# A change to a kernel

A Trainium2 kernel in raw Bass. Each change is traced through the code before it is run; then its result is given, and at the end why.

## The inputs

From the reference program:

~~~python
kernel_name = 'mk_lm_tower_d1_tok_ids1024_r4_413bc0'
~~~

The reference program's inputs, by name, type and shape:

~~~text
x: int32 [8, 512]
L0_tok_embed_table: float32 [500, 256]
L0_tok_conv_w: float32 [256, 1, 31]
L0_tok_conv_b: float32 [256]
L0_attn_w_qkv: float32 [256, 3072]
L0_attn_w_out: float32 [1024, 256]
L0_attn_b_out: float32 [256]
L0_ffn_router_w: float32 [8, 256]
L0_ffn_w1: float32 [256, 3072]
L0_ffn_w2: float32 [3072, 256]
~~~

## The kernel

This version passes the check below. Parts that the changes do not touch are left out, as marked.

~~~python
from contextlib import ExitStack
import concourse.bass as bass
from concourse import mybir
F32 = mybir.dt.float32
F32R = mybir.dt.float32r
BF16 = mybir.dt.bfloat16
I32 = mybir.dt.int32
U32 = mybir.dt.uint32
ALU = mybir.AluOpType
ACT = mybir.ActivationFunctionType
AX = mybir.AxisListType.X
P = 128
BATCHES, SEQ, DIM = 8, 512, 256
TOKENS = BATCHES * SEQ
TAPS = 31
PAD = TAPS // 2
HEADS, DH = 16, 64
INNER = HEADS * DH
SCALE = DH ** -0.5
EPS = 1e-5
BLK = 32
CG = P // BLK
NBLK = SEQ // BLK
GROUPS = DIM // CG
SETS = GROUPS // 4
WIN = 2 * BLK
PITCH = 64
KC = DIM // P
TT = SEQ // P
PAIRS = INNER // P
COLS = P // TT
EXPERTS = 8
NARROW_W, MAXW = 256, 512
# ... lines 34 to 39 left out
ROW = DIM + 2
# ... lines 41 to 43 left out
SLOTS = 8
TOTAL_W = sum(WIDTHS)
class Batch:
    def __init__(self, n, par, half):
        self.n, self.par, self.half = n, par, half
    def nth(self, per, k):
        return self.n * per + k
    def is_first(self, count):
        return isinstance(self.n, int) and self.n < count
class Dispatch:
    def __init__(self, sbuf, sem):
        self.filler = sbuf("filler", [P, ROW])
        self.count = sbuf("count", [P, EXPERTS])
        self.count_i = sbuf("count_i", [P, EXPERTS], I32)
        self.tiles = sbuf("tiles", [P, EXPERTS])
        self.upto = sbuf("upto", [P, EXPERTS, EXPERTS])
        self.end = sbuf("end", [P, EXPERTS])
        self.end_i = sbuf("end_i", [P, EXPERTS], I32)
        self.tile_no = sbuf("tile_no", [1, TABLE])
        self.expert_of = sbuf("expert_of", [1, TABLE], I32)
        self.row_of = sbuf("row_of", [1, TABLE], I32)
        self.apart = sbuf("apart", [1, TABLE], I32)
        self.consts, self.filler_ready, self.ends_ready, self.filled, self.chain, self.ready = (sem(n) for n in (
            "table_consts", "filler_ready", "ends_ready", "filled", "table_chain", "table_ready"))
def wait_apart(engine, sem, value, passed):
    engine.wait_ge(sem, value)
    engine.sem_inc(passed, 1)
def unless_none(fn):
    def part(b, *args):
        if b is not None:
            fn(b, *args)
    return part
def on_all(vector):
    return vector.partition_broadcast(P)
def tower(nc, x, embeddings, conv_w, conv_b, w_qkv, w_out, b_out, router_w, w1, w2, out):
    top = ExitStack()
    with top:
        bank = [top.enter_context(nc.psum_tensor(f"bank{i}", [P, 512], F32)) for i in range(8)]
        def sem(name):
            return top.enter_context(nc.semaphore(name))
        def sbuf(stack, name, shape, dt=F32):
            return stack.enter_context(nc.sbuf_tensor(name, shape, dt))
        taps_d = nc.dram_tensor("taps_d", [DIM + 1, PITCH], F32).ap()
        h_d = nc.dram_tensor("h_d", [TOKENS, DIM], F32).ap()
        queue_d = nc.dram_tensor("queue_d", [FILLER_ROW + P, ROW], F32).ap()
        ident = sbuf(top, "ident", [P, P])
        base = sbuf(top, "base", [P, EXPERTS])
        base0 = sbuf(top, "base0", [P, EXPERTS])
        store = sbuf(top, "store", [P, 3, TOTAL_W])
        table = Dispatch(lambda *args: sbuf(top, *args), sem)
        w1_first = sbuf(top, "w1_first", [P, 2, EXPERTS * MAXW], F32R)
        wqk_hi, wqk_lo = (w1_first[:, n].rearrange("p (k n) -> p k n", k=KC) for n in range(2))
        with ExitStack() as early:
            second_half = sbuf(early, "second_half", [P, 2 * EXPERTS * MAXW])[:]
# ... lines 98 to 120 stand in the diff
    rows = second_half.rearrange("p (i c) -> p i c", c=DIM)
    turned = sbuf("turned", [P, 4, 4, NBLK + 1, BATCHES])
    taps = sbuf("taps", [P, KC, TAPS])
    padded = sbuf("padded", [P, KC, PITCH])
    zeros = sbuf("zeros", [1, PITCH])
    windows = sbuf("windows", [P, GROUPS, WIN])
    banded = sbuf("banded", [P, 2, 16, CG, WIN])
    same_ch = sbuf("same_ch", [P, CG])
    head_rows = sbuf("head_rows", [P, 1])
    tail_rows = sbuf("tail_rows", [P, 1])
# ... lines 131 to 137 stand in the diff
    windows_in = [sem(f"windows_in{q}") for q in range(4)]
    padded_zero, padded_ready, ident_zero, ident_ready, masks_ready = (sem(n) for n in (
        "padded_zero", "padded_ready", "ident_zero", "ident_ready", "masks_ready"))
    rows_turned, turned_ready, banded_ready, conv_done, conv_added = (sem(n) for n in (
        "rows_turned", "turned_ready", "banded_ready", "conv_done", "conv_added"))
    wqk_hi_ready, wqk_lo_ready, wv_turned, wv_copied = (sem(n) for n in (
        "wqk_hi_ready", "wqk_lo_ready", "wv_turned", "wv_copied"))
    def load_windows(eng, q):
        width = 16 * PITCH
        src = bass.AP(taps_d.tensor, 16 * q * PITCH, [[1, BLK], [GROUPS * PITCH, CG], [1, width]])
        eng.dma_start(windows[:, 16 * q:16 * q + 16, :].rearrange("p g w -> p (g w)"), src
                      ).then_inc(windows_in[q], 16)
    with nc.Block() as block:
        @block.sync
        def _(sp):
            sp.dma_start(ids[:], x).then_inc(ids_in, 16)
            sp.dma_start(taps[:], conv_w.rearrange("(p a) o k -> p a (o k)", a=KC)).then_inc(taps_in, 16)
            sp.wait_ge(zeros_ready, 1)
            sp.dma_start(taps_d[DIM:DIM + 1, :], zeros[:]).then_inc(taps_out, 16)
            sp.wait_ge(padded_ready, 1)
            sp.dma_start(taps_d[0:DIM, :].rearrange("(p a) j -> p a j", a=KC), padded[:]).then_inc(taps_out, 16)
# ... lines 159 to 165 stand in the diff
            sp.dma_start(wqk[:], w_qkv.rearrange("(k p) n -> p k n", p=P)[:, :, 0:2 * INNER]).then_inc(wqk_in, 16)
            sp.dma_start(wo[:], w_out.rearrange("(a p) n -> p a n", p=P)).then_inc(wo_in, 16)
            sp.dma_start(bo_all[:], on_all(b_out)).then_inc(wo_in, 16)
# ... lines 169 to 175 stand in the diff
            pool.wait_ge(ident_zero, 1)
            nc.gpsimd.affine_select(out=ident[:], in_=ident[:], compare_op=ALU.not_equal, fill=1.0, base=0,
                                    pattern=[[-1, P]], channel_multiplier=1).then_inc(ident_ready, 1)
            pool.wait_ge(ids_in, 16)
            for i in range(BLK):
                pool.indirect_dma_start(out=rows[:, BLK - 1 - i, :], out_offset=None, in_=embeddings,
                                        in_offset=bass.IndirectOffsetOnAxis(ap=ids[:, i:i + 1].bitcast(U32), axis=0)
                                        ).then_inc(gathered, 16)
            for k in range(KC):
                pool.wait_ge(wqk_hi_ready, k + 1)
                nc.gpsimd.tensor_tensor(wqk_lo[:, k], wqk[:, k], wqk_hi[:, k].bitcast(F32), ALU.subtract
                                        ).then_inc(wqk_lo_ready, 1)
        @block.scalar
        def _(act):
            act.wait_ge(taps_out, 32)
            load_windows(act, 2)
            load_windows(act, 3)
            def make_banded(q):
                act.wait_ge(windows_in[q], 16)
                if q >= 2:
                    act.wait_ge(conv_done, 4 * (q - 1))
                for c in range(CG):
                    last = nc.scalar.activation(banded[:, q % 2, :, c, :], windows[:, 16 * q:16 * q + 16, :],
                                                ACT.Copy, scale=same_ch[:, c:c + 1])
                last.then_inc(banded_ready, 1)
            act.wait_ge(masks_ready, 3)
            make_banded(0)
            make_banded(1)
            act.wait_ge(wqk_in, 16)
            for k in range(KC):
                nc.scalar.activation(wqk_hi[:, k], wqk[:, k], ACT.Copy).then_inc(wqk_hi_ready, 1)
            make_banded(2)
            make_banded(3)
        @block.vector
        def _(dve):
            nc.vector.memset(padded[:], 0.0).then_inc(padded_zero, 1)
            nc.vector.memset(zeros[:], 0.0).then_inc(zeros_ready, 1)
            dve.wait_ge(padded_zero, 1)
            dve.wait_ge(taps_in, 16)
            nc.vector.tensor_copy(padded[:, :, PITCH - TAPS:PITCH], taps[:, :, ::-1]).then_inc(padded_ready, 1)
            dve.wait_ge(ident_ready, 1)
            nc.vector.tensor_reduce(same_ch[:], ident[:].rearrange("p (i c) -> p c i", c=CG), AX, ALU.add
                                    ).then_inc(masks_ready, 1)
            nc.vector.tensor_reduce(tail_rows[:], ident[:, P - CG * PAD:P], AX, ALU.add).then_inc(masks_ready, 1)
            nc.vector.tensor_reduce(head_rows[:], ident[:, 0:P - CG * PAD], AX, ALU.add).then_inc(masks_ready, 1)
            dve.wait_ge(masks_ready, 3)
            def take_turned(s):
                dve.wait_ge(rows_turned, s + 1)
                src = bank[s % 4][:].rearrange("p (g s b) -> p g s b", g=4, s=NBLK)
                dst = turned[:, s % 4]
                nc.vector.tensor_copy(dst[:, :, 1:NBLK], src[:, :, 1:NBLK])
                nc.vector.tensor_scalar(dst[:, :, 0], src[:, :, 0], head_rows[:, 0:1], None, ALU.mult)
                nc.vector.tensor_scalar(dst[:, :, NBLK], src[:, :, 0], tail_rows[:, 0:1], None, ALU.mult
                                        ).then_inc(turned_ready, 1)
            def add_bias(s):
# ... lines 231 to 233 left out
                src = bank[4 + s % 4][:].rearrange("p (g c o) -> p g c o", g=4, c=CG)
                dst = h[:].rearrange("p o (c g) -> p g c o", c=CG)[:, 4 * s:4 * s + 4]
                bias = cb_all[:].rearrange("p (c g) -> p g c", c=CG)[:, 4 * s:4 * s + 4].unsqueeze(3
                    ).to_broadcast([P, 4, CG, BLK])
                nc.vector.tensor_tensor(dst, src, bias, ALU.add).then_inc(conv_added, 1)
            for n in range(4):
                dve.wait_ge(wv_turned, n + 1)
                nc.vector.tensor_copy(wv_t[:, 2 * n:2 * n + 2, :],
                                      bank[n][:].rearrange("p (a k) -> p a k", a=2)).then_inc(wv_copied, 1)
            take_turned(0)
            take_turned(1)
            for s in range(SETS):
                if s + 2 < SETS:
                    take_turned(s + 2)
                add_bias(s)
        @block.tensor
        def _(pe):
            def turn(s):
                if s >= 4:
                    pe.wait_ge(turned_ready, s - 3)
                else:
                    pe.wait_ge(wv_copied, s + 1)
                for g in range(4):
                    last = nc.tensor.transpose(bank[s % 4][:, P * g:P * g + P],
                                               rows.rearrange("p i (c g) -> p g (i c)", c=CG)[:, 4 * s + g],
                                               ident[:])
                last.then_inc(rows_turned, 1)
            def conv(s):
                pe.wait_ge(turned_ready, s + 1)
                pe.wait_ge(banded_ready, s // 4 + 1)
                if s >= 4:
                    pe.wait_ge(conv_added, s - 3)
                for g in range(4):
                    o = bank[4 + s % 4][:, P * g:P * g + P]
                    cols = turned[:, s % 4, g].rearrange("p s b -> p (s b)")
                    m = banded[:, (s // 4) % 2, 4 * (s % 4) + g]
                    nc.tensor.matmul(o, cols[:, 0:P], m[:, :, BLK:WIN], start=True, stop=False)
                    last = nc.tensor.matmul(o, cols[:, BATCHES:BATCHES + P], m[:, :, 0:BLK],
                                            start=False, stop=True)
                last.then_inc(conv_done, 1)
            pe.wait_ge(ident_ready, 1)
            pe.wait_ge(wv_in, 16)
            for n in range(4):
                for a in range(2):
                    for k in range(KC):
                        last = nc.tensor.transpose(bank[n][:, 256 * a + P * k:256 * a + P * k + P],
                                                   wv[:, k, P * (2 * n + a):P * (2 * n + a) + P], ident[:])
                last.then_inc(wv_turned, 1)
            pe.wait_ge(gathered, 16 * BLK)
            turn(0)
            turn(1)
            for s in range(SETS):
                if s + 2 < SETS:
                    turn(s + 2)
                conv(s)
def raw_piece(weights, n):
    w1, w2 = weights
    if n < KC:
        return w1.rearrange("(k p) n -> k p n", p=P)[n]
# ... lines 293 to 301 stand in the diff
        own = NARROW * NARROW_W
        return [(r[:, 0:own].rearrange("p (e w) -> p e w", w=NARROW_W),
                 dst[:, 0:NARROW * MAXW].rearrange("p (e w) -> p e w", w=MAXW)[:, :, 0:NARROW_W]),
                (r[:, own:], dst[:, NARROW * MAXW:])]
    r = r.rearrange("p (c n) -> p c n", n=DIM)
    if n == KC:
        return [(r[:, 0:8].rearrange("p (e c) n -> p e (c n)", c=2),
# ... lines 309 to 320 stand in the diff
    xt_lo = sbuf("xt_lo", [P, 2, KC, SEQ], F32R)
    q = second_half.rearrange("p (b t n) -> p b t n", b=2, t=TT)
    q_max = sbuf("q_max", [P, 2, 8])
    q_sum = sbuf("q_sum", [P, 2, 8])
    q_inv = sbuf("q_inv", [P, 2, 2 * TT, 8])
    k_negmax = sbuf("k_negmax", [P, PAIRS])
    k_exps = sbuf("k_exps", [P, 2, SEQ])
    k_sum = sbuf("k_sum", [P, 2, PAIRS])
    k_inv = sbuf("k_inv", [P, PAIRS])
    k = sbuf("k", [P, TT, INNER])
    context = sbuf("context", [P, PAIRS, P])
    g = sbuf("g", [P, PAIRS, DIM])
    m_hi = sbuf("m_hi", [P, KC, DIM], F32R)
    m_lo = sbuf("m_lo", [P, KC, DIM], F32R)
    stats = sbuf("stats", [P, TT, 6])
    mean_var = sbuf("mean_var", [P, TT, 2])
    var_eps = sbuf("var_eps", [P, TT])
    rstd = sbuf("rstd", [P, TT])
    minus_half = sbuf("minus_half", [P, TT])
    stats2 = sbuf("stats2", [P, TT, 6])
    mean_var2 = sbuf("mean_var2", [P, TT, 2])
    var_eps2 = sbuf("var_eps2", [P, TT])
    rstd2 = sbuf("rstd2", [P, TT])
    x2_t = sbuf("x2_t", [P, KC, SEQ])
    logits_t = x2_t[:, 0, 0:P]
    row = sbuf("row", [P, TT, TOPK, ROW])
    rw = xn[0:EXPERTS, 0]
    rw_t = sbuf("rw_t", [P, KC, COLS])
    prob = sbuf("prob", [P, TT, EXPERTS])
    best = sbuf("best", [P, TT, 8])
    best_at = sbuf("best_at", [P, TT, 8], U32)
    best_atf = sbuf("best_atf", [P, TOPK, TT])
    top_sum = sbuf("top_sum", [P, TT])
    which = sbuf("which", [P, TOPK * TT, EXPERTS])
    counted = sbuf("counted", [P, TT * EXPERTS], BF16)
    place = sbuf("place", [P, TT, EXPERTS])
    placed = sbuf("placed", [P, TOPK * TT, EXPERTS])
    slotf = sbuf("slotf", [P, TOPK * TT])
    slot = sbuf("slot", [P, TOPK * TT], U32)
    before = sbuf("before", [P, P], BF16)
# ... lines 361 to 367 stand in the diff
    ln_chain, stats_ready, var_ready, rstd_ready, xn_ready = (
        sem(n) for n in ("ln_chain", "stats_ready", "var_ready", "rstd_ready", "xn_ready"))
    res_ready, qk_psum, xt_hi_ready, xt_lo_ready, q_chain = (
        sem(n) for n in ("res_ready", "qk_psum", "xt_hi_ready", "xt_lo_ready", "q_chain"))
    q_shifted, q_exp_ready, q_inv_ready, q_ready, k_max_ready = (
        sem(n) for n in ("q_shifted", "q_exp_ready", "q_inv_ready", "q_ready", "k_max_ready"))
    k_exp_ready, k_psum, k_ready, tail_chain, tail_psum = (
        sem(n) for n in ("k_exp_ready", "k_psum", "k_ready", "tail_chain", "tail_psum"))
    ctx_ready, g_ready, m_hi_ready, m_lo_ready, res_added = (
        sem(n) for n in ("ctx_ready", "g_ready", "m_hi_ready", "m_lo_ready", "res_added"))
    stats2_ready, var2_ready, rstd2_ready, row_ready, x2t_ready = (
        sem(n) for n in ("stats2_ready", "var2_ready", "rstd2_ready", "row_ready", "x2t_ready"))
    prob_exp_ready, counted_ready, rank_psum, slots_ready, queued = (
        sem(n) for n in ("prob_exp_ready", "counted_ready", "rank_psum", "slots_ready", "queued"))
    route_chain, logits_psum, logits_ready, dve_passed, pool_passed = (
        sem(n) for n in ("route_chain", "logits_psum", "logits_ready", "dve_passed", "pool_passed"))
    QK_USES, Q_UNITS, TAIL_USES = 2 + 2 * TT + PAIRS, 2 * TT, 12
    LN_LINKS, Q_LINKS, TAIL_LINKS, BEST_LINKS, ROUTE_LINKS = 1, 2 * Q_UNITS, 2, 6, 15
    def qk_bank(use):
        return bank[use % 3]
    def k_bank(c):
        return bank[3 + c % 2]
    def tail_bank(use):
        return bank[5 + use % 3]
    def steps(engine, step):
        b = [Batch(n, n % 2, n // 2) for n in range(BATCHES)]
        step(None, None, b[0], None)
        step(b[0], None, b[1], None)
        step(b[1], b[0], b[2], None)
        with engine.Fori(1, BATCHES // 2) as i:
            even, odd = Batch(i * 2, 0, i), Batch(i * 2 + 1, 1, i)
            step(even, Batch(i * 2 - 1, 1, i - 1), odd, Batch(i * 2 - 2, 0, i - 1))
            step(odd, even, Batch(i * 2 + 2, 0, i + 1), Batch(i * 2 - 1, 1, i - 1))
        step(None, b[BATCHES - 1], None, b[BATCHES - 2])
        step(None, None, None, b[BATCHES - 1])
    with nc.Block() as block:
        @block.sync
        def _(sp):
# ... lines 406 to 429 stand in the diff
                store_h2(prev)
            steps(sp, step)
            sp.wait_ge(w1_lo_ready, 1)
            sp.dma_start(raw_place(store, 3), raw_piece((w1, w2), 3)).then_inc(raw_in[3], 16)
            sp.wait_ge(table.filler_ready, 1)
            sp.dma_start(out[TOKENS:TOKENS + P, :], table.filler[:, 0:DIM]).then_inc(table.filled, 16)
            sp.dma_start(queue_d[FILLER_ROW:FILLER_ROW + P, :], table.filler[:]).then_inc(table.filled, 16)
            sp.wait_ge(table.ends_ready, 1)
            for e in range(EXPERTS):
                at = sp.value_load(table.end_i[0:1, e:e + 1], min_val=0, max_val=FILLER_ROW)
                sp.dma_start(queue_d[bass.ds(at, P), :], table.filler[:]).then_inc(table.filled, 16)
            for s in stored:
                sp.wait_ge(s, 16 * BATCHES // 2)
        @block.gpsimd
        def _(pool):
            nc.gpsimd.memset(minus_half[:], -0.5).then_inc(consts_pool, 1)
            nc.gpsimd.memset(before[:], 1.0).then_inc(consts_pool, 1)
            nc.gpsimd.memset(every[:], 1.0).then_inc(consts_pool, 1)
            nc.gpsimd.memset(context[:], 0.0).then_inc(consts_pool, 1)
            nc.gpsimd.iota(expert_no[:], [[1, EXPERTS]], base=0, channel_multiplier=0,
                           allow_small_or_imprecise_dtypes=True).then_inc(consts_pool, 1)
            nc.gpsimd.iota(base0[:], [[QROWS, EXPERTS]], base=0, channel_multiplier=0,
# ... lines 452 to 458 stand in the diff
            nc.gpsimd.iota(table.tile_no[:], [[1, TABLE]], base=0, channel_multiplier=0,
                           allow_small_or_imprecise_dtypes=True).then_inc(table.consts, 1)
            pool.wait_ge(table.consts, 3)
            nc.gpsimd.affine_select(out=table.upto[:], in_=table.upto[:], compare_op=ALU.is_ge, fill=0.0, base=0,
                                    pattern=[[1, EXPERTS], [-1, EXPERTS]], channel_multiplier=0
                                    ).then_inc(table.consts, 1)
            nc.gpsimd.iota(table.filler[:].bitcast(I32)[:, DIM + 1:ROW], [[1, 1]], base=TOKENS, channel_multiplier=1
                           ).then_inc(table.filler_ready, 1)
            pool.wait_ge(consts_pool, 8)
            nc.gpsimd.affine_select(out=before[:], in_=before[:], compare_op=ALU.is_gt, fill=0.0, base=0,
                                    pattern=[[1, P]], channel_multiplier=-1).then_inc(consts_pool, 1)
            @unless_none
            def residual(b):
                pool.wait_ge(loaded[b.par], (b.half + 1) * 16)
# ... lines 473 to 478 stand in the diff
            def root(b, mv, ve, r, ready, mid, done):
                wait_apart(pool, ready, b.nth(1, 1), pool_passed)
                nc.gpsimd.tensor_scalar(ve[:], mv[:, :, 1], EPS, None, ALU.add).then_inc(mid, 1)
                pool.wait_ge(mid, b.nth(1, 1))
                nc.gpsimd.tensor_tensor(r[:], ve[:], minus_half[:], ALU.pow).then_inc(done, 1)
            @unless_none
            def root1(b):
                root(b, mean_var, var_eps, rstd, stats_ready, var_ready, rstd_ready)
            @unless_none
            def root2(b):
                root(b, mean_var2, var_eps2, rstd2, stats2_ready, var2_ready, rstd2_ready)
            @unless_none
            def q_norm(b, u):
                pool.wait_ge(q_inv_ready, b.nth(Q_UNITS, u + 1))
                v = q[:, b.par, u // 2, 512 * (u % 2):512 * (u % 2) + 512].rearrange("p (h d) -> p h d", d=DH)
                nc.gpsimd.tensor_tensor(v, v, q_inv[:, b.par, u].unsqueeze(2).to_broadcast([P, 8, DH]), ALU.mult
                                        ).then_inc(q_ready, 1)
            @unless_none
            def enqueue(b):
                wait_apart(pool, slots_ready, b.nth(1, 1), pool_passed)
                for c in range(TOPK):
                    for t in range(TT):
                        pool.indirect_dma_start(
                            out=queue_d, in_=row[:, t, c, :], in_offset=None,
                            out_offset=bass.IndirectOffsetOnAxis(ap=slot[:, TT * c + t:TT * c + t + 1], axis=0)
                        ).then_inc(queued, 16)
            @unless_none
            def w1_pads(last):
                pool.wait_ge(qk_psum, BATCHES * QK_USES)
                pool.wait_ge(tail_psum, last.nth(TAIL_USES, 2))
                for kk in range(KC):
                    for part in range(2):
                        pad = w1_parts[kk][:, part].bitcast(F32)[:, 0:NARROW * MAXW]
                        nc.gpsimd.memset(pad.rearrange("p (e w) -> p e w", w=MAXW)[:, :, NARROW_W:MAXW], 0.0
                                         ).then_inc(w1_zero, 1)
            def step(b, prev, nxt, old):
                enqueue(old)
                if b is None:
                    w1_pads(prev)
                q_norm(b, 0)
                q_norm(b, 1)
                q_norm(b, 2)
                q_norm(b, 3)
                q_norm(b, 4)
                q_norm(b, 5)
                q_norm(b, 6)
                q_norm(b, 7)
                root1(nxt)
                root2(prev)
                residual(nxt)
            steps(pool, step)
            pool.wait_ge(queued, 16 * TOPK * TT * BATCHES)
        @block.scalar
        def _(act):
# ... lines 533 to 537 left out
            def xt_high(b, kk):
                copy(xt_hi[:, b.par, kk], qk_bank(kk)[:], [(qk_psum, b.nth(QK_USES, kk + 1))], xt_hi_ready)
            @unless_none
            def q_exps(b, u):
                act.wait_ge(q_shifted, b.nth(Q_UNITS, u + 1))
                v = q[:, b.par, u // 2, 512 * (u % 2):512 * (u % 2) + 512]
                nc.scalar.activation(v, v, ACT.Exp, scale=SCALE).then_inc(q_exp_ready, 1)
            @unless_none
            def k_exp(b, c):
                act.wait_ge(k_max_ready, b.nth(PAIRS, c + 1))
                if c >= 2 or not (b.is_first(1)):
                    act.wait_ge(k_psum, b.nth(PAIRS, c - 1))
                nc.scalar.activation(k_exps[:, c % 2], qk_bank(10 + c)[:], ACT.Exp, bias=k_negmax[:, c:c + 1],
                                     accum_out=k_sum[:, b.par, c:c + 1]).then_inc(k_exp_ready, 1)
# ... lines 552 to 575 left out
            def w1_high(last, kk):
                act.wait_ge(raw_in[kk], 16)
                act.wait_ge(qk_psum, BATCHES * QK_USES)
                act.wait_ge(tail_psum, last.nth(TAIL_USES, 2))
                for src, dst in piece(store, kk, w1_parts[kk][:, 0]):
# ... lines 581 to 623 left out
        def _(dve):
            dve.wait_ge(rw_turned, 1)
            nc.vector.memset(rw_t[:, :, EXPERTS:COLS], 0.0).then_inc(rw_copied, 1)
            nc.vector.tensor_copy(rw_t[:, :, 0:EXPERTS],
                                  bank[0][:, 0:KC * EXPERTS].rearrange("p (k e) -> p k e", k=KC)
# ... lines 629 to 637 left out
            def ln_stats(b):
                dve.wait_ge(loaded[b.par], (b.half + 1) * 16)
                for t in range(TT):
                    last = nc.vector.bn_stats(stats[:, t], h_in[:, b.par, t])
# ... lines 642 to 646 left out
            def ln_apply(b):
                dve.wait_ge(rstd_ready, b.nth(1, 1))
                if not (b.is_first(1)):
                    dve.wait_ge(qk_psum, b.nth(QK_USES, 2 - QK_USES))
                for t in range(TT):
                    last = nc.vector.tensor_scalar(xn[:, t], h_in[:, b.par, t], mean_var[:, t, 0:1], rstd[:, t:t + 1],
                                                   ALU.subtract, ALU.mult)
                last.then_inc(xn_ready, 1)
            @unless_none
            def xt_low(b, kk):
                dve.wait_ge(xt_hi_ready, b.nth(KC, kk + 1))
                nc.vector.tensor_tensor(xt_lo[:, b.par, kk], qk_bank(kk)[:], xt_hi[:, b.par, kk].bitcast(F32),
                                        ALU.subtract).then_inc(xt_lo_ready, 1)
            @unless_none
            def q_shift(b, u):
# ... lines 662 to 665 left out
                v = q[:, b.par, u // 2, 512 * (u % 2):512 * (u % 2) + 512].rearrange("p (h d) -> p h d", d=DH)
# ... lines 667 to 669 left out
            def q_total(b, u):
                dve.wait_ge(q_exp_ready, b.nth(Q_UNITS, u + 1))
                v = q[:, b.par, u // 2, 512 * (u % 2):512 * (u % 2) + 512].rearrange("p (h d) -> p h d", d=DH)
                link(nc.vector.tensor_reduce(q_sum[:, u % 2], v, AX, ALU.add), q_chain, b, Q_LINKS,
                     min(2 * u + 3, Q_LINKS))
                nc.vector.reciprocal(q_inv[:, b.par, u], q_sum[:, u % 2]).then_inc(q_inv_ready, 1)
            @unless_none
            def k_max(b, c):
                dve.wait_ge(qk_psum, b.nth(QK_USES, 11 + c))
                if not (b.is_first(1)):
# ... lines 680 to 683 left out
            def context_take(b, n):
                if n == 0:
                    dve.wait_ge(k_exp_ready, b.nth(PAIRS, PAIRS))
                    link(nc.vector.reciprocal(k_inv[:], k_sum[:, b.par]), tail_chain, b, TAIL_LINKS, 1)
# ... lines 688 to 701 left out
            def add_attention(b):
                dve.wait_ge(res_ready, b.nth(1, 1))
                for n in range(2):
                    dve.wait_ge(tail_psum, b.nth(TAIL_USES, 8 + n))
                    r = res[:, b.par, 2 * n:2 * n + 2]
# ... lines 707 to 709 left out
            def ln2_stats(b):
                dve.wait_ge(res_added, b.nth(2, 2))
                for t in range(TT):
                    last = nc.vector.bn_stats(stats2[:, t], res[:, b.par, t])
# ... lines 714 to 718 left out
            def ln2_apply(b):
                dve.wait_ge(rstd2_ready, b.nth(1, 1))
                if not (b.is_first(1)):
                    dve.wait_ge(queued, b.nth(16 * TOPK * TT, 0))
                for t in range(TT):
                    last = nc.vector.tensor_scalar(row[:, t, :, 0:DIM],
                                                   res[:, b.par, t].unsqueeze(1).to_broadcast([P, TOPK, DIM]),
# ... lines 726 to 751 left out
            def route_slots(b):
# ... lines 753 to 761 left out
                then(nc.vector.tensor_copy(row[:].bitcast(I32)[:, :, :, DIM + 1],
                                           token_no[:].unsqueeze(2).to_broadcast([P, TT, TOPK])))
                then(nc.vector.tensor_scalar(token_no[:], token_no[:], float(SEQ), None, ALU.add))
                dve.wait_ge(rank_psum, b.nth(1, 1))
                rank = tail_bank(11)[:, P:P + (TT + 1) * EXPERTS].rearrange("p (t e) -> p t e", e=EXPERTS)
                then(nc.vector.tensor_tensor(place[:], rank[:, 0:TT], base[:].unsqueeze(1).to_broadcast(
                    [P, TT, EXPERTS]), ALU.add))
                then(nc.vector.tensor_tensor(base[:], rank[:, TT], base[:], ALU.add))
# ... lines 770 to 777 left out
            def w1_low(last, kk):
                dve.wait_ge(w1_hi_ready, kk + 1)
                hi, lo = (piece(store, kk, w1_parts[kk][:, part]) for part in range(2))
# ... lines 781 to 831 left out
            def taken(rows, n):
                at[0] += n
                return space[0:rows, at[0] - n:at[0]]
# ... lines 835 to 837 left out
            chained(nc.vector.tensor_copy(table.end_i[:], base[:]))
            chained(nc.vector.tensor_tensor(table.count[:], base[:], base0[:], ALU.subtract))
# ... lines 840 to 869 left out
        def _(pe):
            pe.wait_ge(rw_in, 16)
            for kk in range(KC):
                last = nc.tensor.transpose(bank[0][:, EXPERTS * kk:EXPERTS * kk + EXPERTS], rw[:, P * kk:P * kk + P],
                                           ident[0:EXPERTS, 0:EXPERTS])
# ... lines 875 to 877 left out
            def first(b):
                return b.is_first(1)
            def qk_free(b, use):
                prev = use - 3
                if prev < 0:
                    if first(b):
                        return
                    pe.wait_ge(k_exp_ready, b.nth(PAIRS, prev + 1))
                elif prev < 2:
                    pe.wait_ge(xt_lo_ready, b.nth(KC, prev + 1))
                elif prev < 2 + Q_UNITS:
# ... lines 889 to 894 left out
            def tail_free(b, use):
                prev = use - 3
                if prev < 0 and first(b):
# ... lines 898 to 901 left out
            def xt(b, kk):
                pe.wait_ge(xn_ready, b.nth(1, 1))
                qk_free(b, kk)
                for t in range(TT):
                    last = nc.tensor.transpose(qk_bank(kk)[:, P * t:P * t + P], xn[:, t, P * kk:P * kk + P], ident[:])
# ... lines 907 to 915 left out
            def q_unit(b, u):
# ... lines 917 to 921 left out
                split_product(qk_bank(2 + u)[:], [
                    (xt_hi[:, b.par, kk, t:t + P], xt_lo[:, b.par, kk, t:t + P],
                     wqk_hi[:, kk, c:c + 512], wqk_lo[:, kk, c:c + 512]) for kk in range(KC)]
                ).then_inc(qk_psum, 1)
            @unless_none
            def k_unit(b, c):
                qk_free(b, 10 + c)
                w = slice(INNER + P * c, INNER + P * c + P)
                split_product(qk_bank(10 + c)[:], [
                    (wqk_hi[:, kk, w], wqk_lo[:, kk, w], xt_hi[:, b.par, kk], xt_lo[:, b.par, kk])
                    for kk in range(KC)]).then_inc(qk_psum, 1)
            @unless_none
            def k_turn(b, c):
                pe.wait_ge(k_exp_ready, b.nth(PAIRS, c + 1))
                if c >= 2 or not first(b):
                    pe.wait_ge(k_ready, b.nth(PAIRS, c - 1))
                for t in range(TT):
                    last = nc.tensor.transpose(k_bank(c)[:, P * t:P * t + P], k_exps[:, c % 2, P * t:P * t + P],
                                               ident[:])
                last.then_inc(k_psum, 1)
            @unless_none
            def context_of(b, n):
# ... lines 944 to 946 left out
                for a in range(4):
                    for t in range(TT):
                        for half in range(2):
                            c = P * (4 * n + a) + DH * half
                            last = nc.tensor.matmul(
                                tail_bank(n)[DH * half:DH * half + DH, DH * a:DH * a + DH], k[:, t, c:c + DH],
                                q[:, b.par, t, c:c + DH], start=(t == 0), stop=(t == TT - 1),
# ... lines 954 to 956 left out
            def g_of(b, n):
                pe.wait_ge(ctx_ready, b.nth(2, n // 2 + 1))
                tail_free(b, 2 + n)
                for a in range(2):
                    last = nc.tensor.matmul(tail_bank(2 + n)[:, DIM * a:DIM * a + DIM], context[:, 2 * n + a],
                                            wo[:, 2 * n + a], start=True, stop=True)
                last.then_inc(tail_psum, 1)
            @unless_none
            def m_of(b):
                pe.wait_ge(g_ready, b.nth(4, 4))
                tail_free(b, 6)
                for kk in range(KC):
                    for a in range(PAIRS):
                        last = nc.tensor.matmul(tail_bank(6)[:, DIM * kk:DIM * kk + DIM],
                                                wv_t[:, a, P * kk:P * kk + P], g[:, a],
# ... lines 972 to 974 left out
            def attention_of(b):
                pe.wait_ge(m_hi_ready, b.nth(1, 1))
                pe.wait_ge(m_lo_ready, b.nth(1, 1))
                for n in range(2):
                    tail_free(b, 7 + n)
                    for a in range(2):
                        t = P * (2 * n + a)
                        last = split_product(tail_bank(7 + n)[:, DIM * a:DIM * a + DIM], [
                            (xt_hi[:, b.par, kk, t:t + P], xt_lo[:, b.par, kk, t:t + P], m_hi[:, kk], m_lo[:, kk])
# ... lines 984 to 986 left out
            def x2_turn(b):
                pe.wait_ge(row_ready, b.nth(1, 1))
                for kk in range(KC):
                    tail_free(b, 9 + kk)
                    for t in range(TT):
                        last = nc.tensor.transpose(tail_bank(9 + kk)[:, P * t:P * t + P],
                                                   row[:, t, 0, P * kk:P * kk + P], ident[:])
# ... lines 994 to 1005 left out
            def router_turn(b):
                pe.wait_ge(logits_ready, b.nth(1, 1))
                nc.tensor.transpose(tail_bank(11)[:, 0:P], logits_t, ident[:]).then_inc(tail_psum, 1)
# ... lines 1009 to 1058 left out
def experts(nc, ctx, sem, bank, ident, store, raw_in, table, queue_d, out, w1_parts, w1_lo_ready, w1_zero):
    def sbuf(name, shape, dt=F32):
        return ctx.enter_context(nc.sbuf_tensor(name, shape, dt))
    w2_hi = sbuf("w2_hi", [P, EXPERTS * FC, DIM], F32R)
    w2_lo = sbuf("w2_lo", [P, EXPERTS * FC, DIM], F32R)
    rows = sbuf("queue_rows", [P, SLOTS, ROW])
# ... lines 1065 to 1071 left out
    rows_in = [sem(f"rows_in{i}") for i in range(SLOTS)]
    pads_zero = sem("pads_zero")
    w2_hi_ready, w2_lo_ready, x_turned, x_hi_ready, x_lo_ready, up_done, relu_ready, act_ready = (sem(n) for n in (
        "w2_hi_ready", "w2_lo_ready", "x_turned", "x_hi_ready", "x_lo_ready", "up_done", "relu_ready", "act_ready"))
    act_turned, a_hi_ready, a_lo_ready, down_done, y_ready, pool_passed3 = (sem(n) for n in (
        "act_turned", "a_hi_ready", "a_lo_ready", "down_done", "y_ready", "pool_passed3"))
    halves_zero = sem("halves_zero")
    added = [sem(f"added{i}") for i in range(2)]
# ... lines 1080 to 1082 left out
    def all_turns(engine, step):
        def of_turn(turn):
            last = engine.value_load(table.expert_of[0:1, bass.ds(turn * SLOTS + SLOTS - 1, 1)], min_val=0,
# ... lines 1086 to 1095 left out
    with nc.Block() as block:
        @block.sync
        def _(sp):
            sp.wait_ge(table.ready, 1)
            sp.wait_ge(table.filled, 16 * (EXPERTS + 2))
            def load(j, u, turn):
                at = sp.value_load(table.row_of[0:1, bass.ds(j, 1)], min_val=0, max_val=FILLER_ROW)
                if turn is not None:
                    sp.wait_ge(added[u % 2], (turn * (SLOTS // 2) + u // 2 + 1) * 16)
                sp.dma_start(rows[:, u], queue_d[bass.ds(at, P), :]).then_inc(rows_in[u], 16)
# ... lines 1106 to 1113 left out
        def _(pool):
# ... lines 1115 to 1119 left out
            def add(j, u, pair):
# ... lines 1121 to 1125 left out
                elif not isinstance(j, int) or j > 2:
                    differs16 = pool.value_load(table.apart[0:1, bass.ds(j, 1)], min_val=0, max_val=16)
                    wait_apart(pool, added[1 - u % 2], (pair + u % 2 - 1) * 16 + differs16, pool_passed3)
                pool.indirect_dma_start(
                    out=out, in_=y[:, u % 2, :], in_offset=None, compute_op=ALU.add,
                    out_offset=bass.IndirectOffsetOnAxis(ap=rows[:, u, DIM + 1:ROW].bitcast(U32), axis=0)
# ... lines 1132 to 1141 left out
        def _(act):
            def w2_high(n):
                act.wait_ge(raw_in[n], 16)
                for src, dst in piece(store, n, w2_hi):
                    last = nc.scalar.activation(dst, src, ACT.Copy)
                last.then_inc(w2_hi_ready, 1)
            def x_high(j, u):
                need(act, x_turned, j + 1)
                need(act, up_done, j - 1)
                nc.scalar.activation(x_hi[:, u % 2], bank[u % 2][:, 0:DIM], ACT.Copy).then_inc(x_hi_ready, 1)
            def take_relu(j, u, width):
                need(act, up_done, j + 1)
                need(act, act_ready, j - 1)
                nc.scalar.activation(relu[:, u % 2, 0:width], bank[2 + u % 2][:, 0:width], ACT.Relu
                                     ).then_inc(relu_ready, 1)
            def act_high(j, u, width):
                need(act, act_turned, j + 1)
                need(act, down_done, j - 1)
                nc.scalar.activation(a_hi[:, u % 2, 0:width], bank[4 + u % 2][:, 0:width], ACT.Copy
                                     ).then_inc(a_hi_ready, 1)
            def take_y(j, u, pair):
                need(act, down_done, j + 1)
                need(act, added[u % 2], pair * 16)
                nc.scalar.activation(y[:, u % 2], bank[6 + u % 2][:, 0:DIM], ACT.Copy).then_inc(y_ready, 1)
# ... lines 1166 to 1183 left out
        def _(dve):
            def w2_low(n):
                dve.wait_ge(w2_hi_ready, n - 1)
                for (src, hi), (_, dst) in zip(piece(store, n, w2_hi), piece(store, n, w2_lo)):
                    last = nc.vector.tensor_tensor(dst, src, hi.bitcast(F32), ALU.subtract)
                last.then_inc(w2_lo_ready, 1)
            def x_low(j, u):
                need(dve, x_hi_ready, j + 1)
                nc.vector.tensor_tensor(x_lo[:, u % 2], bank[u % 2][:, 0:DIM], x_hi[:, u % 2].bitcast(F32),
                                        ALU.subtract).then_inc(x_lo_ready, 1)
            def square(j, u, width):
                need(dve, relu_ready, j + 1)
                need(dve, act_turned, j - 1)
                nc.vector.scalar_tensor_tensor(out=act_w[:, u % 2, 0:width], in0=relu[:, u % 2, 0:width],
                                               scalar=rows[:, u, DIM:DIM + 1], in1=relu[:, u % 2, 0:width],
                                               op0=ALU.mult, op1=ALU.mult).then_inc(act_ready, 1)
            def act_low(j, u, width):
                need(dve, a_hi_ready, j + 1)
                nc.vector.tensor_tensor(a_lo[:, u % 2, 0:width], bank[4 + u % 2][:, 0:width],
# ... lines 1203 to 1217 left out
        def _(pe):
            def x_turn(j, u, slot, turn):
                need(pe, rows_in[slot], (turn + 1) * 16)
                need(pe, x_lo_ready, j - 1)
                for k in range(KC):
                    last = nc.tensor.transpose(bank[u % 2][:, P * k:P * k + P], rows[:, slot, P * k:P * k + P],
                                               ident[:])
# ... lines 1225 to 1232 left out
            def up(j, u, e, width):
                need(pe, x_lo_ready, j + 1)
                need(pe, act_ready, j - 1)
                w = bass.ds(e * MAXW, width)
                split_product(bank[2 + u % 2][:, 0:width], [
# ... lines 1238 to 1240 left out
            def act_turn(j, u, width):
                need(pe, act_ready, j + 1)
                need(pe, a_lo_ready, j - 1)
                for f in range(width // P):
                    last = nc.tensor.transpose(bank[4 + u % 2][:, P * f:P * f + P], act_w[:, u % 2, P * f:P * f + P],
                                               ident[:])
                last.then_inc(act_turned, 1)
            def down(j, u, e, width):
# ... lines 1249 to 1252 left out
                at = [bass.ds(e * (FC * DIM) + f * DIM, DIM) for f in range(chunks)]
                split_product(bank[6 + u % 2][:, 0:DIM], [
                    (a_hi[:, u % 2, P * f:P * f + P], a_lo[:, u % 2, P * f:P * f + P], hi[:, at[f]], lo[:, at[f]])
                    for f in range(chunks)], 3 * chunks).then_inc(down_done, 1)
            def load_expert(j):
                return pe.value_load(table.expert_of[0:1, bass.ds(j, 1)], min_val=0, max_val=EXPERTS - 1)
# ... lines 1259 to 1286 left out
def kernel(**inputs):
# ... lines 1288 to 1292 left out
    for name in _INS:
        a = np.ascontiguousarray(inputs[name])
        if name == "x":
            a = np.concatenate([a[:, SEQ - PAD:], a[:, :SEQ - PAD]], axis=1)
            a = np.ascontiguousarray(a.reshape(BATCHES, NBLK, BLK).transpose(1, 0, 2).reshape(P, BLK))
# ... lines 1298 to 1302 left out
    return r.results[0]["out"][:TOKENS].reshape(BATCHES, SEQ, DIM)
~~~

## The check

Each version is built for the chip and then run in the instruction-level simulator with its race detector on. The run must end, and the outputs must be finite and agree with the reference within bounds. A version can fail by a data race, a semaphore race, a deadlock, NaN or inf, wrong values, a read of memory that it has not written, or a refusal by the build. The simulator fills memory that was never written with NaN and refuses most reads of bytes that still belong to an earlier tile.

## Change 1, to the kernel above

~~~diff
--- before.py
+++ after.py
@@ -98,23 +98,25 @@
         w1_second = sbuf(top, "w1_second", [P, 2, EXPERTS * MAXW], F32R)
         w1_parts = (w1_first, w1_second)
         w1_hi_ready, w1_lo_ready, w1_zero = (sem(n) for n in ("w1_hi_ready", "w1_lo_ready", "w1_zero"))
-        h_stored = [sem(f"h_stored{n}") for n in range(3)]
+        h_stored = sem("h_stored")
+        loaded = [sem(f"loaded{i}") for i in range(2)]
         raw_in = [sem(f"raw_in{n}") for n in range(4)]
         with ExitStack() as attn_ctx:
             wv_t = sbuf(attn_ctx, "wv_t", [P, PAIRS, DIM])
             wo = sbuf(attn_ctx, "wo", [P, PAIRS, DIM])
             bo_all = sbuf(attn_ctx, "bo_all", [P, DIM])
+            h_in = sbuf(attn_ctx, "h_in", [P, 2, TT, DIM])
             with ExitStack() as conv_ctx:
                 convolve(nc, conv_ctx, sem, bank, ident, x, embeddings, conv_w, conv_b, w_qkv, w_out, b_out,
-                         taps_d, h_d, store, h_stored, second_half, wqk_hi, wqk_lo, wv_t, wo, bo_all)
+                         taps_d, store, h_in, loaded, second_half, wqk_hi, wqk_lo, wv_t, wo, bo_all)
             with ExitStack() as ctx:
-                attend(nc, ctx, sem, bank, ident, base, base0, router_w, w1, w2, h_d, store, h_stored, raw_in,
+                attend(nc, ctx, sem, bank, ident, base, base0, router_w, w1, w2, h_d, store, h_in, loaded, h_stored, raw_in,
                        table, queue_d, out, second_half, wqk_hi, wqk_lo, wv_t, wo, bo_all,
                        w1_parts, w1_hi_ready, w1_lo_ready, w1_zero)
         with ExitStack() as ctx:
             experts(nc, ctx, sem, bank, ident, store, raw_in, table, queue_d, out, w1_parts, w1_lo_ready, w1_zero)
 def convolve(nc, ctx, sem, bank, ident, x, embeddings, conv_w, conv_b, w_qkv, w_out, b_out,
-             taps_d, h_d, store, h_stored, second_half, wqk_hi, wqk_lo, wv_t, wo, bo_all):
+             taps_d, store, h_in, loaded, second_half, wqk_hi, wqk_lo, wv_t, wo, bo_all):
     def sbuf(name, shape, dt=F32):
         return ctx.enter_context(nc.sbuf_tensor(name, shape, dt))
     ids = sbuf("ids", [P, BLK], I32)
@@ -131,7 +133,7 @@
     cb_all = sbuf("cb_all", [P, DIM])
     h = store[:].rearrange("p a n -> p (a n)")[:, 0:BLK * DIM].rearrange("p (o c) -> p o c", c=DIM)
     wqk = sbuf("wqk", [P, KC, 2 * INNER])
-    wv = sbuf("wv", [P, KC, INNER])
+    wv = h_in[:].rearrange("p b t c -> p (b t c)").rearrange("p (k n) -> p k n", k=KC)
     ids_in, taps_in, bias_in, wqk_in, wv_in, wo_in = (sem(n) for n in (
         "ids_in", "taps_in", "bias_in", "wqk_in", "wv_in", "wo_in"))
     taps_out, gathered, zeros_ready = (sem(n) for n in ("taps_out", "gathered", "zeros_ready"))
@@ -159,7 +161,7 @@
             sp.wait_ge(taps_out, 32)
             load_windows(sp, 0)
             load_windows(sp, 1)
-            sp.dma_start(wv[:], w_qkv.rearrange("(k p) n -> p k n", p=P)[:, :, 2 * INNER:3 * INNER]
+            sp.dma_start(wv, w_qkv.rearrange("(k p) n -> p k n", p=P)[:, :, 2 * INNER:3 * INNER]
                          ).then_inc(wv_in, 16)
             sp.dma_start(cb_all[:], on_all(conv_b)).then_inc(bias_in, 16)
             sp.wait_ge(gathered, 16 * BLK)
@@ -169,7 +171,8 @@
             sp.wait_ge(wo_in, 32)
             sp.wait_ge(conv_added, SETS)
             for b in range(2):
-                store_h(sp, h_d, store, b).then_inc(h_stored[b], 16)
+                sp.dma_start(h_in[:, b], stored_h(store, b).rearrange("s (i t c) -> s i t c", t=TT, c=DIM)
+                             ).then_inc(loaded[b], 16)
         @block.gpsimd
         def _(pool):
             nc.gpsimd.memset(ident[:], 0.0).then_inc(ident_zero, 1)
@@ -293,9 +296,10 @@
     return w2.rearrange("(h c p) n -> h p c n", p=P, h=2)[n - KC]
 def raw_place(store, n):
     return store[:, n % 3] if n < KC else store[:, n % 3].rearrange("p (c n) -> p c n", n=DIM)
+def stored_h(store, b):
+    return store[b::BATCHES].rearrange("p a n -> p (a n)")[:, 0:BLK * DIM]
 def store_h(sp, h_d, store, b):
-    rows = store[b::BATCHES].rearrange("p a n -> p (a n)")[:, 0:BLK * DIM]
-    return sp.dma_start(h_d.rearrange("(b s o) c -> s b (o c)", b=BATCHES, o=BLK)[:, b], rows)
+    return sp.dma_start(h_d.rearrange("(b s o) c -> s b (o c)", b=BATCHES, o=BLK)[:, b], stored_h(store, b))
 def piece(store, n, dst):
     r = store[:, n % 3]
     if n < KC:
@@ -309,12 +313,11 @@
                  dst[:, 0:NARROW * FC].rearrange("p (e c) n -> p e (c n)", c=FC)[:, :, 0:2 * DIM]),
                 (r[:, 8:12], dst[:, NARROW * FC:NARROW * FC + 4])]
     return [(r, dst[:, NARROW * FC + 4:])]
-def attend(nc, ctx, sem, bank, ident, base, base0, router_w, w1, w2, h_d, store, h_stored, raw_in,
+def attend(nc, ctx, sem, bank, ident, base, base0, router_w, w1, w2, h_d, store, h_in, loaded, h_stored, raw_in,
            table, queue_d, out, second_half, wqk_hi, wqk_lo, wv_t, wo, bo_all,
            w1_parts, w1_hi_ready, w1_lo_ready, w1_zero):
     def sbuf(name, shape, dt=F32):
         return ctx.enter_context(nc.sbuf_tensor(name, shape, dt))
-    h_in = sbuf("h_in", [P, 2, TT, DIM])
     res = sbuf("res", [P, 2, TT, DIM])
     xn = sbuf("xn", [P, TT, DIM])
     xt_hi = sbuf("xt_hi", [P, 2, KC, SEQ], F32R)
@@ -361,7 +364,6 @@
     every = sbuf("every", [P, P], BF16)
     expert_no = sbuf("expert_no", [P, EXPERTS])
     token_no = sbuf("token_no", [P, TT])
-    loaded = [sem(f"loaded{i}") for i in range(2)]
     stored = [sem(f"stored{i}") for i in range(2)]
     consts_pool, rw_in, rw_turned, rw_copied = (
         sem(n) for n in ("consts_pool", "rw_in", "rw_turned", "rw_copied"))
@@ -406,24 +408,27 @@
             sp.dma_start(rw, router_w).then_inc(rw_in, 16)
             @unless_none
             def load(b):
-                if not (b.is_first(2)):
-                    sp.wait_ge(xn_ready, b.nth(1, -1))
-                    sp.wait_ge(res_ready, b.nth(1, -1))
+                if b.is_first(2):
+                    if b.n == 1:
+                        for later in [*range(2, BATCHES), 0]:
+                            store_h(sp, h_d, store, later).then_inc(h_stored, 16)
+                    return
+                sp.wait_ge(xn_ready, b.nth(1, -1))
+                sp.wait_ge(res_ready, b.nth(1, -1))
                 if b.is_first(3):
-                    sp.wait_ge(h_stored[b.n], 16 if b.n < 2 else 16 * (BATCHES - 2))
+                    sp.wait_ge(h_stored, 16 * (BATCHES - 1))
+                    for par in range(2):
+                        sp.wait_ge(loaded[par], 16)
                 first = b.n * SEQ if isinstance(b.n, int) else (b.n % BATCHES) * SEQ
-                sp.dma_start(h_in[:, b.par], h_d[bass.ds(first, SEQ), :].rearrange("(t p) c -> p t c", p=P)
+                sp.dma_start(h_in[:, b.par], h_d[bass.ds(first, SEQ), :].rearrange("(p t) c -> p t c", t=TT)
                              ).then_inc(loaded[b.par], 16)
-                if b.is_first(2) and b.n == 1:
-                    for later in range(2, BATCHES):
-                        store_h(sp, h_d, store, later).then_inc(h_stored[2], 16)
                 if b.is_first(3) and b.n == 2:
                     for n in range(3):
                         sp.dma_start(raw_place(store, n), raw_piece((w1, w2), n)).then_inc(raw_in[n], 16)
             @unless_none
             def store_h2(b):
                 sp.wait_ge(res_added, b.nth(2, 2))
-                sp.dma_start(out[bass.ds(b.n * SEQ, SEQ), :].rearrange("(t p) c -> p t c", p=P), res[:, b.par]
+                sp.dma_start(out[bass.ds(b.n * SEQ, SEQ), :].rearrange("(p t) c -> p t c", t=TT), res[:, b.par]
                              ).then_inc(stored[b.par], 16)
             def step(b, prev, nxt, old):
                 load(nxt)
@@ -452,7 +457,7 @@
                            allow_small_or_imprecise_dtypes=True).then_inc(consts_pool, 1)
             nc.gpsimd.iota(base[:], [[QROWS, EXPERTS]], base=0, channel_multiplier=0,
                            allow_small_or_imprecise_dtypes=True).then_inc(consts_pool, 1)
-            nc.gpsimd.iota(token_no[:], [[P, TT]], base=0, channel_multiplier=1,
+            nc.gpsimd.iota(token_no[:], [[1, TT]], base=0, channel_multiplier=TT,
                            allow_small_or_imprecise_dtypes=True).then_inc(consts_pool, 1)
             nc.gpsimd.memset(table.filler[:], 0.0).then_inc(table.consts, 1)
             nc.gpsimd.memset(table.upto[:], 1.0).then_inc(table.consts, 1)
@@ -473,6 +478,8 @@
                 if not (b.is_first(2)):
                     pool.wait_ge(stored[b.par], b.half * 16)
                     pool.wait_ge(row_ready, b.nth(1, -1))
+                elif b.n == 0:
+                    pool.wait_ge(xn_ready, 1)
                 nc.gpsimd.tensor_tensor(res[:, b.par], h_in[:, b.par],
                                         bo_all[:].unsqueeze(1).to_broadcast([P, TT, DIM]), ALU.add
                                         ).then_inc(res_ready, 1)
~~~

### Trace

1. The hunks in order.
 - Tower: `h_stored` becomes one semaphore. `loaded` (two semaphores) and `h_in` [P,2,TT,DIM] move outward, and the argument lists change.
 - Convolve: `wv` becomes a view of `h_in`, and its DMA takes `wv` instead of `wv[:]`.
 - End of convolve's SP: two SBUF-to-SBUF DMAs into `h_in[:, b]` on `loaded[b]` replace two stores to `h_d`.
 - `stored_h` is split out of `store_h`.
 - Attend: its own `h_in` and `loaded` go.
 - `load`: batches 0 and 1 return early, the stores of batches 2..7 and 0 move, and the waits and token pattern change.
 - `store_h2`: pattern `(p t)`.
 - `token_no`: iota [[1,TT]], multiplier TT.
 - `residual`: a wait on `xn_ready` for batch 0.

2. Shape and space of the alias. `h_in` holds 2*4*256 = 2048 floats per partition, and `wv` needs KC*INNER = 2*1024 = 2048. The split "p (k n)" with k=2 gives [128,2,1024], which is what `wv[:, k, P*(2n+a):...]` indexes. Convolve loses an 8 KiB tensor and gains the outer one; attend moves one. The total at each point is unchanged.

3. Can the new DMA overwrite `wv` while the PE still reads it? The PE reads it in 16 transposes before any `turn`, each group of four incrementing `wv_turned`. DVE runs `dve.wait_ge(wv_turned, n + 1)` for n=0..3 before `take_turned(0)`, and only afterwards `add_bias`, which increments `conv_added`. SP runs `sp.wait_ge(conv_added, SETS)` before the loop. Matmuls complete in program order on the TensorEngine, as the Trainium skill's TensorE page states, so the increment on the last transpose covers its group. The read is ordered before the write. The wv load is itself covered, since PE waited `wv_in` 16.

4. Source pattern of the copy. `store[b::8]` is 16 partitions s, each with 32*256 = 8192 floats, viewed as [16,8,4,256]. The destination is [128,4,256]. Both have 131072 elements. Partition comes from dim 0 on the source (step 8 rows), and i, t, c run contiguously inside the row, so the Trainium skill's rule in the SBUF page, that partitions come from dim 0 alone, is kept. Shapes differ in rank; `load_windows` in the passing kernel pairs a [32,4,1024] source with a [128,1024] destination, so element-order pairing is accepted there with a DRAM source. Walking in order, (s,i) goes to partition 8s+i and token 32s+4i+t = 4p+t. Example: s=1, i=2, t=3 gives token 43, partition 10, 4*10+3=43.

5. Do all token users follow 4p+t? `load` reads "(p t) c" with t=4: row first+4p+t. `store_h2` writes the same. `token_no` = t + 4p, then adds SEQ per batch. Inside attention the columns of `xt` are t*128+p, a permutation of tokens. The q softmax is per token and head; the k sum and context sum over all tokens, so order only alters rounding. Residual, `row` and routing slots are indexed by the same (p,t). The slot order within an expert changes, but the row carries its token number. The printed lines hold no remaining (t p) use.

6. Run `load` by hand. b0 returns with nothing issued; `loaded[0]` is 16 from convolve. b1 issues stores for 2,3,4,5,6,7,0, seven DMAs, so `h_stored` ends at 112 = 16*(8-1). b2 waits `xn_ready` 1, `res_ready` 1, `h_stored` 112 and both `loaded` at 16, then writes `h_in[:,0]`. Is batch 1 ever read from `h_d`? The loop loads n=3..8, and 8 % 8 = 0, so rows 0 and 2..7 are read, all written. Nothing reads batch 1.

7. Does the weight load into `store` collide with the new copies? `raw_place(store, 0..2)` is issued after b2's waits. The seven stores are complete at 112, which no partial sum reaches because only seven 16s exist. The direct copies of batches 0 and 1 are complete at `loaded[0]`, `loaded[1]` >= 16. All eight row sets have been read, so the overwrite is safe.

8. Counts on `loaded`. Consumers wait (half+1)*16: b0, b1 at 16, b2, b3 at 32. The second increment on `loaded[0]` follows `xn_ready` 1 and `res_ready` 1, so both DVE's and Pool's waits have passed. For `loaded[1]`, load(3) needs both at 2. The last load, n=8, waits `xn_ready` 7 and `res_ready` 7, which batch 6 meets. No wait can be met by a mixture of increments.

9. Does the added Pool wait hang? For b0 Pool runs `root1(b0)`, incrementing `rstd_ready`, then `residual(b0)` waits `xn_ready` 1. DVE's `ln_apply(b0)` needs only `rstd_ready` 1, its qk wait being skipped for the first batch. Everything needing `res_ready` for batch 0 (`add_attention`, load(2)) belongs to later steps; load(1) no longer waits on anything. DVE's `step` order is left out, but the only Pool result that printed `ln_apply(b0)` needs precedes the new wait. For `b.n == 0` the index is a plain int, since the symbolic case takes the first branch.

10. Order of `xn` against the rw DMA: `rw = xn[0:EXPERTS, 0]` is still turned by PE and DVE waits `rw_turned` before its steps. `bo_all` was waited by SP through `wo_in` 32 before convolve ended. Attend's tensors lie on convolve's addresses, but the two DMAs left running touch only `store` and `h_in`, which outlive both.

11. Weighing. No fault appeared in ordering, counts, tokens or lifetimes. The riskiest access is the DMA into `h_in` over `wv`, closed by `dve.wait_ge(wv_turned, n + 1)` followed by `conv_added`; the remaining doubt is the rank mismatch of that DMA and DVE's unprinted step order. The forecast is a pass.

Verdict before the run: it passes the check (chance of passing: 86 in 100).

### Result

The version passed the check.

## Why change 1 passed

A near version was refused by the build:

~~~text
AssertionError: ran out of SBUF while allocating tensor wv (dt.float32[128, 2, 1024]); need 8192B, have 4992B (base=224352, top=229344)
  line 1308, in kernel: tower(nc, *args, out)
  line 110, in tower: convolve(nc, conv_ctx, sem, bank, ident, x, embeddings, conv_w, conv_b, w_qkv, w_out, b_out,
  line 136, in convolve: wv = sbuf("wv", [P, KC, INNER])
  line 121, in sbuf: return ctx.enter_context(nc.sbuf_tensor(name, shape, dt))
~~~

From that version to this one:

~~~diff
--- before.py
+++ after.py
@@ -134,5 +134,5 @@
     h = store[:].rearrange("p a n -> p (a n)")[:, 0:BLK * DIM].rearrange("p (o c) -> p o c", c=DIM)
     wqk = sbuf("wqk", [P, KC, 2 * INNER])
-    wv = sbuf("wv", [P, KC, INNER])
+    wv = h_in[:].rearrange("p b t c -> p (b t c)").rearrange("p (k n) -> p k n", k=KC)
     ids_in, taps_in, bias_in, wqk_in, wv_in, wo_in = (sem(n) for n in (
         "ids_in", "taps_in", "bias_in", "wqk_in", "wv_in", "wo_in"))
@@ -162,5 +162,5 @@
             load_windows(sp, 0)
             load_windows(sp, 1)
-            sp.dma_start(wv[:], w_qkv.rearrange("(k p) n -> p k n", p=P)[:, :, 2 * INNER:3 * INNER]
+            sp.dma_start(wv, w_qkv.rearrange("(k p) n -> p k n", p=P)[:, :, 2 * INNER:3 * INNER]
                          ).then_inc(wv_in, 16)
             sp.dma_start(cb_all[:], on_all(conv_b)).then_inc(bias_in, 16)
@@ -411,5 +411,5 @@
                 if b.is_first(2):
                     if b.n == 1:
-                        for later in range(2, BATCHES):
+                        for later in [*range(2, BATCHES), 0]:
                             store_h(sp, h_d, store, later).then_inc(h_stored, 16)
                     return
@@ -417,5 +417,5 @@
                 sp.wait_ge(res_ready, b.nth(1, -1))
                 if b.is_first(3):
-                    sp.wait_ge(h_stored, 16 * (BATCHES - 2))
+                    sp.wait_ge(h_stored, 16 * (BATCHES - 1))
                     for par in range(2):
                         sp.wait_ge(loaded[par], 16)
~~~

The move of `h_in` out of `attend` makes it live while `convolve` allocates, and that is where the change could most easily break. The near version kept `wv = sbuf("wv", [P, KC, INNER])` beside it. The message gives the rule: `wv` needs 8192 B, 4992 B remain (229344 - 224352), so it is 3200 B short.

The passing line `wv = h_in[:].rearrange(...)` adds no bytes: both hold 2048 floats per partition, so the outer `h_in` simply replaces the 8 KiB that `wv` took.

The alias then needs an order, which the code supplies. PE's transposes of `wv` raise `wv_turned`. DVE runs `dve.wait_ge(wv_turned, n + 1)` for all four n before any `add_bias`. SP runs `sp.wait_ge(conv_added, SETS)`, 16, before it copies into `h_in`.

The near diff also adds batch 0 to the stores and raises the wait from 96 to 112. The last load has n = 8, and 8 % 8 = 0 reads batch 0 from `h_d`. In the near version no printed line writes those rows; that path was not run, since the build stopped first.

On a chip. No chip run of this version is shown, and a pass in the simulator leaves that open.

The trace in hindsight. The forecast was right. Step 2 decided the space question and step 3 the order of the alias; step 6 found the reload of batch 0 and counted the seven stores, batch 0's among them. The result settles the doubt of step 4, whether the copy's two sides of different rank pair as intended: the build took them and the values agreed. It also settles, for the simulator, the doubt of step 9, which rested on DVE's left-out step order: no deadlock occurred. Step 5 covered only printed lines for token order, and the agreeing outputs support it.

To carry over. When a buffer moves to an outer scope in raw Bass, check that it still fits beside the inner scope's tensors; where an inner tensor becomes a view of it, trace the wait chain from that view's last reader to the buffer's first new write.
